# A change to a kernel

A Trainium2 kernel in Tile for eight cores. Each change is traced through the code before it is run; then its result is given, and at the end why.

## The inputs

From the reference program:

~~~python
kernel_name = 'mk_conv_preact_d1_conv_nchw512_2eafdf'
def setup_float32(seed: int = 0):
    np.random.seed(seed)
    _w = jnp.asarray
    def _rec_inputs():
        import jax
        import jax.numpy as jnp
        _gk = jax.random.key(0)
        x = -0.0002928 + 1 * jax.random.normal(jax.random.fold_in(_gk, 1), (8, 512, 32, 32), jnp.float32)
        return x
    x = _rec_inputs()
    def _L0_conv_setup():
        import jax, jax.numpy as jnp
        import numpy as np
        B, C1, C2, N, F, HEADS, E = (8, 512, 512, 2, 32, 4, 0.5)
        C = int(C2 * E)
        HD = C // HEADS
        BN_EPS = 0.001
        def conv2d(x, w, pad):
            return jax.lax.conv_general_dilated(x, w, (1, 1), [(pad, pad), (pad, pad)], dimension_numbers=('NCHW', 'OIHW', 'NCHW'))
        def bn_eval(x, p):
            g, b, m, v = p
            s = (g / jnp.sqrt(v + BN_EPS))[:, None, None]
            return (x - m[:, None, None]) * s + b[:, None, None]
        def cbs(x, w, p, pad):
            return jax.nn.silu(bn_eval(conv2d(x, w, pad), p))
        def bot_attention(x, qkv_w, rw, rh):
            b, c, h, w = x.shape
            hw = h * w
            qkv = conv2d(x, qkv_w, 0).reshape(b, 3, HEADS, HD, hw)
            q, k, v = (qkv[:, 0], qkv[:, 1], qkv[:, 2])
            r = (rw + rh).reshape(1, HEADS, HD, hw)
            logits = jnp.einsum('bhdi,bhdj->bhij', q, k + r) * HD ** (-0.5)
            a = jax.nn.softmax(logits, axis=-1)
            out = jnp.einsum('bhij,bhdj->bhdi', a, v)
            return out.reshape(b, c, h, w)
        key = jax.random.key(0)
        ks = iter(jax.random.split(key, 32))
        def nrm(shape, s=0.05):
            return jax.random.normal(next(ks), shape, jnp.float32) * s
        def bnp(cc):
            return jnp.stack([1.0 + 0.1 * jax.random.normal(next(ks), (cc,), jnp.float32), 0.1 * jax.random.normal(next(ks), (cc,), jnp.float32), 0.1 * jax.random.normal(next(ks), (cc,), jnp.float32), 0.5 + jax.random.uniform(next(ks), (cc,), jnp.float32)])
        return {'x': jax.random.normal(next(ks), (B, C1, F, F), jnp.float32), 'cv1_w': nrm((2 * C, C1, 1, 1)), 'cv1_bn': bnp(2 * C), 'cv2_w': nrm((C2, (2 + N) * C, 1, 1)), 'cv2_bn': bnp(C2), 'm_cv1_w': nrm((N, C, C, 3, 3)), 'm_cv1_bn': jnp.stack([bnp(C) for _ in range(N)]), 'm_qkv_w': nrm((N, 3 * C, C, 1, 1)), 'm_rw': jax.random.normal(next(ks), (N, 1, HEADS, HD, 1, F), jnp.float32), 'm_rh': jax.random.normal(next(ks), (N, 1, HEADS, HD, F, 1), jnp.float32), 'm_cv2_w': nrm((N, C, C, 1, 1)), 'm_cv2_bn': jnp.stack([bnp(C) for _ in range(N)])}
    _L0_conv_all = _L0_conv_setup()
    _L0_conv_in = {k: v for k, v in _L0_conv_all.items() if k in ('cv1_w', 'cv1_bn', 'cv2_w', 'cv2_bn', 'm_cv1_w', 'm_cv1_bn', 'm_qkv_w', 'm_rw', 'm_rh', 'm_cv2_w', 'm_cv2_bn', )}
    del _L0_conv_all
    return {
        "x": x,
        "L0_conv_cv1_w": _L0_conv_in["cv1_w"],
        "L0_conv_cv1_bn": _L0_conv_in["cv1_bn"],
        "L0_conv_cv2_w": _L0_conv_in["cv2_w"],
        "L0_conv_cv2_bn": _L0_conv_in["cv2_bn"],
        "L0_conv_m_cv1_w": _L0_conv_in["m_cv1_w"],
        "L0_conv_m_cv1_bn": _L0_conv_in["m_cv1_bn"],
        "L0_conv_m_qkv_w": _L0_conv_in["m_qkv_w"],
        "L0_conv_m_rw": _L0_conv_in["m_rw"],
        "L0_conv_m_rh": _L0_conv_in["m_rh"],
        "L0_conv_m_cv2_w": _L0_conv_in["m_cv2_w"],
        "L0_conv_m_cv2_bn": _L0_conv_in["m_cv2_bn"],
    }
def setup_inputs():
    return {k: jnp.asarray(v).astype(jnp.bfloat16) for k, v in setup_float32(0).items()}
~~~

## The kernel

This version passes the check below.

~~~python
from contextlib import ExitStack
import concourse.bass as bass
from concourse import mybir
from concourse.libnrt import PhysicalAddress
from concourse.masks import make_identity
from concourse.replica_groups import get_dma_mask_from_physical, logical_to_physical_core_id
BF = mybir.dt.bfloat16
F32 = mybir.dt.float32
ACT = mybir.ActivationFunctionType
ALU = mybir.AluOpType
ENG = mybir.EngineType
GROUPS = [list(range(8))]
def input_shard_spec():
    mesh = ("core_a", "core_b", "hbm")
    return {
        "x": (mesh, None, None, None),
        "L0_conv_m_cv1_w": ("core_a", "core_b", "hbm", None, None),
        "L0_conv_m_qkv_w": ("core_a", "core_b", "hbm", None, None),
        "L0_conv_m_cv2_w": ("core_a", "core_b", "hbm", None, None),
        "L0_conv_cv2_w": (("core_a", "core_b"), "hbm", None, None),
    }
def kernel(tc, ins, outs):
    with ExitStack() as es:
        K(tc, ins, outs[0], es).run()
class K:
    def __init__(self, tc, ins, out, es):
        self.tc, self.nc, self.ins, self.out, self.es = tc, tc.nc, ins, out, es
        pool = lambda name, bufs, **k: es.enter_context(tc.tile_pool(name=name, bufs=bufs, **k))
        self.cp = pool("cp", 1)
        self.pp = pool("pp", 2)
        PS = bass.MemoryType.PSUM
        self.psS = pool("psS", 2, space=PS)
        self.psA = pool("psA", 1, space=PS)
        self.psM = pool("psM", 3, space=PS)
        self.dr = pool("dr", 1, space=bass.MemoryType.DRAM)
    def pS(self, dt=F32, shape=(128, 2, 512)):
        return self.psS.tile(list(shape), dt, name="pS", tag="pS")
    def pA(self):
        return self.psA.tile([128, 4, 65], F32, name="pA", tag="pA")
    def pA_warm(self):
        return self.psA.tile([128, 512], F32, name="pA", tag="pA")
    def pM(self, dt=F32, shape=(128, 512)):
        return self.psM.tile(list(shape), dt, name="pM", tag="pM")
    def load(self):
        nc, cp, ins = self.nc, self.cp, self.ins
        self.x_sb = cp.tile([128, 4, 1024], BF, name="x_sb")
        xv = ins["x"][0].rearrange("(t p) h w -> p t (h w)", p=128)
        self.m1n = m1n = cp.tile([128, 1152], BF, name="m1n", tag="v", bufs=2)
        self.w1n = w1n = cp.tile([128, 4, 512], BF, name="w1n", tag="q", bufs=2)
        self.qkn = qkn = cp.tile([128, 3, 128], BF, name="qkn")
        self.m2n = m2n = cp.tile([128, 128], BF, name="m2n")
        self.c2n = c2n = cp.tile([128, 512], BF, name="c2n", tag="ship", bufs=2)
        self.bnn = bnn = cp.tile([64, 128], BF, name="bnn")
        self.rw = cp.tile([128, 2, 2, 32], BF, name="rw")
        self.rh = cp.tile([128, 2, 2, 32], BF, name="rh")
        nc.sync.dma_start(m1n[:], ins["L0_conv_m_cv1_w"][0].rearrange("o i a b -> o (i a b)"))
        for t in range(4):
            (nc.sync if t % 2 else nc.scalar).dma_start(self.x_sb[:, t], xv[:, t])
        nc.scalar.dma_start(w1n[:], ins["L0_conv_cv1_w"].rearrange("(t p) i a b -> p t (i a b)", p=128))
        nc.sync.dma_start(bnn[0:16], ins["L0_conv_cv1_bn"].rearrange("k (t p) -> (k t) p", p=128))
        nc.sync.dma_start(bnn[16:32], ins["L0_conv_cv2_bn"].rearrange("k (t p) -> (k t) p", p=128))
        nc.sync.dma_start(bnn[32:48], ins["L0_conv_m_cv1_bn"].rearrange("n k (t p) -> (n k t) p", p=128))
        nc.sync.dma_start(bnn[48:64], ins["L0_conv_m_cv2_bn"].rearrange("n k (t p) -> (n k t) p", p=128))
        nc.sync.dma_start(qkn[:], ins["L0_conv_m_qkv_w"][0].rearrange("(j o) i a b -> o j (i a b)", j=3))
        nc.sync.dma_start(m2n[:], ins["L0_conv_m_cv2_w"][0].rearrange("o i a b -> o (i a b)"))
        nc.sync.dma_start(c2n[:], ins["L0_conv_cv2_w"].rearrange("o i a b -> o (i a b)"))
        for n in range(2):
            nc.sync.dma_start(self.rw[:, n], ins["L0_conv_m_rw"][n].rearrange("z (t e) d a b -> (z e d) t (a b)", e=2))
            nc.sync.dma_start(self.rh[:, n], ins["L0_conv_m_rh"][n].rearrange("z (t e) d a b -> (z e d) t (a b)", e=2))
    def warm(self, n):
        for _ in range(n):
            self.nc.tensor.matmul(self.wps[:], self.wz[:, 0:128], self.wz[:], start=True, stop=True)
    def constants(self):
        nc, cp = self.nc, self.cp
        self.RC = cp.tile([128, 64], F32, name="RC")
        self.nrc = 0
        self.late = []
        self.step = 0
        self.ones = cp.tile([128, 16], BF, name="ones")
        nc.vector.memset(self.ones[:], 1.0)
        self.wz = cp.tile([128, 512], BF, name="wz", tag="z")
        nc.vector.memset(self.wz[:], 0.0)
        self.wps = self.pA_warm()
        self.ident = ident = cp.tile([128, 128], BF, name="ident")
        make_identity(nc, ident[:])
        self.gm = gm = cp.tile([128, 128], F32, name="gm", tag="ship", bufs=2)
        nc.gpsimd.memset(gm[:], 1.0 / 16.0)
        gm3 = gm[:].rearrange("p (a b) -> p a b", b=16)
        nc.gpsimd.affine_select(out=gm3, in_=gm3, compare_op=ALU.is_ge, fill=0.0, base=0,
                                pattern=[[-16, 8], [0, 16]], channel_multiplier=1)
        nc.gpsimd.affine_select(out=gm3, in_=gm3, compare_op=ALU.is_ge, fill=0.0, base=15,
                                pattern=[[16, 8], [0, 16]], channel_multiplier=-1)
        self.eps = cp.tile([128, 2], F32, name="eps")
        nc.vector.memset(self.eps[:, 0:1], 1e-5)
        nc.vector.memset(self.eps[:, 1:2], 1e-3)
        self.tiny = cp.tile([128, 1], F32, name="tiny")
        nc.scalar.activation(self.tiny[:], self.eps[:, 0:1], ACT.Sqrt)
        for y in self.yp:
            for r in (0, 33):
                nc.gpsimd.memset(y[:, :, r, :], 0.0)
                nc.gpsimd.memset(y[:, :, 1:33, r], 0.0)
        self.y0 = cp.tile([128, 2, 1024], BF, name="y0")
    def bn_transpose(self):
        self.pbn = self.pS(BF, (128, 64))
        self.nc.tensor.transpose(self.pbn[:], self.bnn[:], self.ident[0:64, 0:64])
    def bn_gather(self):
        nc, cp, pbn = self.nc, self.cp, self.pbn
        self.prm = prm = cp.tile([128, 4, 16], F32, name="prm")
        nc.vector.tensor_copy(prm[:, :, 0:8].rearrange("p k (a t) -> p a k t", a=2),
                              pbn[:, 0:32].rearrange("p (a k t) -> p a k t", a=2, k=4))
        for i in range(2):
            nc.vector.tensor_copy(prm[:, :, 8 + 4 * i:12 + 4 * i].rearrange("p k (n t) -> p n k t", n=2),
                                  pbn[:, 32 + 16 * i:48 + 16 * i].rearrange("p (n k t) -> p n k t", n=2, k=4))
        self.bnt = cp.tile([128, 16], F32, name="bntmp")
        nc.scalar.activation(self.bnt[:], prm[:, 3], ACT.Sqrt, bias=self.eps[:, 1:2])
    def bn_params(self):
        nc, cp = self.nc, self.cp
        g, b, m, v = (self.prm[:, k] for k in range(4))
        self.hs = hs = cp.tile([128, 16], F32, name="hs")
        self.hb = hb = cp.tile([128, 16], F32, name="hb")
        self.fs = fs = cp.tile([128, 16], F32, name="fs")
        self.fb = fb = cp.tile([128, 16], F32, name="fb")
        tmp = self.bnt
        nc.vector.reciprocal(tmp[:], tmp[:])
        nc.vector.tensor_tensor(fs[:], tmp[:], g, op=ALU.mult)
        nc.vector.tensor_tensor(tmp[:], fs[:], m, op=ALU.mult)
        nc.vector.tensor_tensor(fb[:], b, tmp[:], op=ALU.subtract)
        self.ns = ns = cp.tile([128, 16], F32, name="ns")
        nc.gpsimd.tensor_scalar(hs[:], fs[:], 0.5, 0.0, op0=ALU.mult, op1=ALU.add)
        nc.gpsimd.tensor_scalar(ns[:], fs[:], -0.5, 0.0, op0=ALU.mult, op1=ALU.add)
        nc.gpsimd.tensor_scalar(hb[:], fb[:], 0.5, 0.0, op0=ALU.mult, op1=ALU.add)
    def wino_weights(self):
        nc, pp = self.nc, self.pp
        w = self.m1n[:].rearrange("o (i a b) -> o b a i", a=3, b=3)
        t = pp.tile([128, 3, 128], F32, name="P", tag="P", bufs=5)
        self.u12 = u = pp.tile([128, 2, 3, 128], BF, name="P", tag="P", bufs=5)
        nc.gpsimd.tensor_tensor(t[:], w[:, 0], w[:, 2], op=ALU.add)
        nc.gpsimd.tensor_tensor(u[:, 0], t[:], w[:, 1], op=ALU.add)
        nc.gpsimd.tensor_tensor(u[:, 1], t[:], w[:, 1], op=ALU.subtract)
    def prep_weights(self, i):
        nc = self.nc
        if i == 0:
            w = self.m1n[:].rearrange("o (i a b) -> o b a i", a=3, b=3)
            blocks = [w[:, b, a] for b in (0, 2) for a in range(3)]
        elif i == 1:
            blocks = [self.u12[:, b, a] for b in range(2) for a in range(3)]
        else:
            blocks = [self.qkn[:, j] for j in range(3)] + [self.m2n[:]] + [self.c2n[:, 128 * k:128 * k + 128] for k in range(4)]
        nb = len(blocks)
        pw = self.pS(BF, (128, 16, 128))
        for b in range(nb):
            nc.tensor.transpose(pw[:, b], blocks[b], self.ident[:])
        if i == 1:
            nc.scalar.mul(self.mine[i], pw[:, 0:nb], 0.5)
        else:
            nc.scalar.copy(self.mine[i], pw[:, 0:nb])
    def send_weights(self, i):
        cc, every = self.cc, self.every
        inc = cc.remote_dma_broadcast_einops(every[i][:], self.mine[i].rearrange("p a b -> p (a b)"),
                                             remote_sem=cc.sems[i], repeat="R p f -> S p R f")
        return inc
    def w_conv(self, n, kt, j, dy, m):
        i, half = (0, j // 3) if j in (0, 3) else (1, j - 1)
        c = 128 * (3 * half + dy)
        return self.every[i][:, 4 * n + 2 * m + kt, c:c + 128]
    def w_qk(self, n, kt, j, m):
        ot = 2 * j + m
        return self.every[2][:, 4 * n + 2 * (ot // 3) + kt, 128 * (ot % 3):128 * (ot % 3) + 128]
    def w_v(self, n, kt):
        return self.every[2][:, 4 * n + 2 + kt, 128:384]
    def w_m2(self, n, kt, m):
        return self.every[2][:, 4 * n + 2 * m + kt, 384:512]
    def w_c2(self, kt, m):
        c = 512 + 128 * (kt % 4)
        return self.every[2][:, 2 * m + kt // 4, c:c + 128]
    def cv1_weights(self, kt):
        nc = self.nc
        pw = self.pM(BF, (128, 512))
        for ot in range(4):
            nc.tensor.transpose(pw[:, 128 * ot:128 * ot + 128], self.w1n[:, ot, 128 * kt:128 * kt + 128], self.ident[:])
        nc.scalar.copy(self.w1T[:, kt], pw[:])
    def gn_stats(self):
        nc, cp, x_sb = self.nc, self.cp, self.x_sb
        st = cp.tile([128, 3, 2, 6], F32, name="st")
        self.mv = mv = cp.tile([128, 4, 2], F32, name="mv")
        junk = cp.tile([128, 1024], BF, name="junk", tag="rr")
        self.sq = sq = cp.tile([128, 4], F32, name="sq")
        for t in (0, 1, 2):
            for h in range(2):
                nc.vector.bn_stats(st[:, t, h], x_sb[:, t, 512 * h:512 * h + 512])
            nc.vector.bn_aggr(mv[:, t], st[:, t].rearrange("p a b -> p (a b)"))
        nc.scalar.activation(junk[:], x_sb[:, 3], ACT.Identity, scale=1.0 / 1024, accum_out=mv[:, 3, 0:1])
        nc.scalar.activation(junk[:], x_sb[:, 3], ACT.Square, scale=1.0 / 32, accum_out=mv[:, 3, 1:2])
        nc.vector.tensor_mul(sq[:, 0:3], mv[:, 0:3, 0], mv[:, 0:3, 0])
        nc.vector.tensor_add(mv[:, 0:3, 1], mv[:, 0:3, 1], sq[:, 0:3])
    def gn_groups_mm(self):
        mv = self.mv
        self.pg = pg = self.pS(F32, (128, 4, 2))
        self.nc.tensor.matmul(pg[:].rearrange("p a b -> p (a b)"), self.gm[:], mv[:].rearrange("p a b -> p (a b)"), start=True, stop=True)
    def gn_groups(self):
        nc, cp = self.nc, self.cp
        sq, pg = self.sq, self.pg
        gst = cp.tile([128, 4, 2], F32, name="gst")
        self.gsc = gsc = cp.tile([128, 4], F32, name="gsc")
        self.gbi = gbi = cp.tile([128, 4], F32, name="gbi")
        nc.vector.tensor_copy(gst[:], pg[:])
        nc.vector.tensor_mul(sq[:], gst[:, :, 0], gst[:, :, 0])
        nc.vector.tensor_sub(gsc[:], gst[:, :, 1], sq[:])
        nc.scalar.activation(gsc[:], gsc[:], ACT.Sqrt, bias=self.eps[:, 0:1])
        self.bn_gather()
        nc.vector.reciprocal(gsc[:], gsc[:])
        nc.vector.scalar_tensor_tensor(gbi[:], gst[:, :, 0], -1.0, gsc[:], op0=ALU.mult, op1=ALU.mult)
    def gn_apply(self):
        nc = self.nc
        gsc, gbi = self.gsc, self.gbi
        self.xn = self.cp.tile([128, 4, 1024], BF, name="xn", tag="xn")
        for t in range(4):
            nc.vector.tensor_scalar(self.xn[:, t], self.x_sb[:, t], gsc[:, t:t + 1], gbi[:, t:t + 1], op0=ALU.mult, op1=ALU.add)
    def silu_act(self, dst, p, slot, key=None, folded=False):
        sc, bi = (2.0, 0.0) if folded else (self.fs[:, slot:slot + 1], self.fb[:, slot:slot + 1])
        self.nc.scalar.activation(dst, p, ACT.Silu, bias=bi, scale=sc)
    def silu(self, dst, p, slot, key=None, folded=False, slow=False):
        nc = self.nc
        n = 1
        for s in p.shape[1:]:
            n *= s
        self.flush(3)
        T = self.pp.tile([128, 512], F32, name="T", tag="T", bufs=5)
        v = lambda t: t[:, 0:n] if len(dst.shape) == 2 else t[:, 0:n].rearrange("p (r w) -> p r w", w=32)
        h = p
        if not folded:
            H = self.pp.tile([128, 512], F32, name="H", tag="H", bufs=4)
            nc.vector.tensor_scalar(H[:, 0:n], p, self.hs[:, slot:slot + 1], self.hb[:, slot:slot + 1], op0=ALU.mult, op1=ALU.add)
            h = v(H)
        stages = [lambda: nc.scalar.activation(T[:, 0:n], p if folded else H[:, 0:n], ACT.Tanh),
                  lambda: nc.vector.scalar_tensor_tensor(dst, v(T), 1.0, h, op0=ALU.add, op1=ALU.mult)]
        self.push(key, stages, slow)
    def silu2(self, dst, p, slot, extra, key=None, act=False, pool=False, part=None, slow=False):
        nc = self.nc
        Z = self.pp.tile([128, 2, 256], BF, name="Z", tag="Z", bufs=2)
        z = Z[:] if len(dst.shape) == 3 else Z[:].rearrange("p k (r w) -> p k r w", w=32)
        if act:
            for m in range(2):
                nc.scalar.activation(Z[:, m], p[:, m], ACT.Silu, bias=self.fb[:, slot + m:slot + m + 1], scale=self.fs[:, slot + m:slot + m + 1])
            nc.vector.tensor_tensor(dst, extra, z, op=ALU.add)
            return
        self.flush(3)
        T = self.pp.tile([128, 512], F32, name="T", tag="T", bufs=5)
        H = self.pp.tile([128, 512], F32, name="H", tag="H", bufs=4)
        for m in range(2):
            sc, bi = self.hs[:, slot + m:slot + m + 1], self.hb[:, slot + m:slot + m + 1]
            if part is None:
                nc.vector.tensor_scalar(H[:, 256 * m:256 * m + 256], p[:, m], sc, bi, op0=ALU.mult, op1=ALU.add)
            else:
                nc.vector.scalar_tensor_tensor(H[:, 256 * m:256 * m + 256], p[:, m], sc, part[:, m], op0=ALU.mult, op1=ALU.add)
        def finish():
            nc.vector.scalar_tensor_tensor(Z[:].rearrange("p k f -> p (k f)"), T[:], 1.0, H[:], op0=ALU.add, op1=ALU.mult)
            (nc.gpsimd if pool else nc.vector).tensor_tensor(dst, extra, z, op=ALU.add)
        self.push(key, [lambda: nc.scalar.activation(T[:], H[:], ACT.Tanh), finish], slow)
    def push(self, key, stages, slow):
        if not slow:
            stages.pop(0)()
        self.late.append((key, self.step, stages))
    def flush(self, keep=0):
        while len(self.late) > keep:
            for f in self.late.pop(0)[2]:
                f()
    def need(self, *keys):
        for x in self.late:
            if x[0] in keys:
                for f in x[2]:
                    f()
        self.late = [x for x in self.late if x[0] not in keys]
    def age(self):
        for x in self.late:
            if x[1] < self.step:
                x[2].pop(0)()
        self.late = [x for x in self.late if x[2]]
    def inner(self, i, k, r0, nr):
        return self.yp[i][:, k, 1 + r0:1 + r0 + nr, 1:33]
    def cv1(self, m, h):
        nc = self.nc
        p = self.pM()[:] if m < 2 or h else self.pS()[:, 0]
        for kt in range(4):
            nc.tensor.matmul(p, self.w1T[:, kt, 128 * m:128 * m + 128], self.xn[:, kt, 512 * h:512 * h + 512],
                             start=kt == 0, stop=kt == 3)
        if m < 2:
            self.silu(self.y0[:, m, 512 * h:512 * h + 512], p, m, key=f"c{h}", slow=True)
        else:
            self.silu_act(self.inner(0, m - 2, 16 * h, 16), p.rearrange("p (r w) -> p r w", w=32), m)
    def vtrans(self, n, r0, nr, kt=slice(0, 2), eng=("v", "v", "g", "g")):
        self.need(*(f"y{b}" for b in range(max(r0 - 1, 0) // 8, (r0 + nr - 2) // 8 + 1)))
        e = {"v": self.nc.vector, "g": self.nc.gpsimd}
        y = self.yp[n]
        d = [y[:, kt, r0:r0 + nr, k:k + 31:2] for k in range(4)]
        for g, j, x0, x1, op in zip(eng, (1, 2, 0, 3), (1, 2, 0, 1), (2, 1, 2, 3), (ALU.add,) + (ALU.subtract,) * 3):
            e[g].tensor_tensor(self.V[:, kt, j, r0:r0 + nr], d[x0], d[x1], op=op)
    def conv_half(self, c, pair):
        nc, pp = self.nc, self.pp
        n, m, r0, nr, silu = c["arg"]
        k = 16 * nr
        slot = 8 + 2 * n + m
        sc, nsc, bi = (t[:, slot:slot + 1] for t in (self.hs, self.ns, self.hb))
        p = c[pair] = self.pM()[:]
        for half, j in enumerate(pair):
            i = 0
            for kt in range(2):
                for dy in range(3):
                    nc.tensor.matmul(p[:, half * k:half * k + k], self.w_conv(n, kt, j, dy, m), self.V[:, kt, j, dy + r0:dy + r0 + nr],
                                     start=i == 0, stop=i == 5)
                    i += 1
        if pair == (1, 2):
            C = pp.tile([128, 256], F32, name="C", tag="C")
            T = c["T"] = pp.tile([128, 512], F32, name="T", tag="T", bufs=5)
            ev, od = (T[:, 0:2 * k].rearrange("p (a b) -> p b a", b=2)[:, i] for i in range(2))
            nc.vector.tensor_scalar(C[:, 0:k], p[:, 0:k], sc, bi, op0=ALU.mult, op1=ALU.add)
            nc.vector.scalar_tensor_tensor(ev, p[:, k:2 * k], sc, C[:, 0:k], op0=ALU.mult, op1=ALU.add)
            nc.vector.scalar_tensor_tensor(od, p[:, k:2 * k], nsc, C[:, 0:k], op0=ALU.mult, op1=ALU.add)
        if len(c) == 4:
            T, p = c["T"], c[0, 3]
            ev, od = (T[:, 0:2 * k].rearrange("p (a b) -> p b a", b=2)[:, i] for i in range(2))
            nc.vector.scalar_tensor_tensor(ev, p[:, 0:k], sc, ev, op0=ALU.mult, op1=ALU.add)
            nc.vector.scalar_tensor_tensor(od, p[:, k:2 * k], nsc, od, op0=ALU.mult, op1=ALU.add)
            silu(self.z[:, m, 32 * r0:32 * (r0 + nr)], T[:, 0:2 * k], slot, key="z", folded=True)
    def conv(self, n, m, r0, nr, silu):
        c = {"arg": (n, m, r0, nr, silu)}
        self.conv_half(c, (1, 2))
        self.conv_half(c, (0, 3))
    def new_z(self):
        self.z = self.cp.tile([128, 2, 1024], BF, name="z", tag="z")
    def new_part(self):
        self.part = self.cp.tile([128, 4, 4, 256], BF, name="part", tag="xn")
    def layer_tiles(self, n):
        cp, nc = self.cp, self.nc
        self.q = cp.tile([128, 2, 1024], BF, name="q", tag="q", bufs=2)
        self.kr = cp.tile([128, 2, 1024], BF, name="kr", tag="kr", bufs=2)
        self.v = cp.tile([128, 8, 4, 65], BF, name="v", tag="v", bufs=2)
        self.rr = cp.tile([128, 2, 32, 32], BF, name="rr", tag="rr")
        nc.gpsimd.memset(self.v[:, :, :, 64:65], 1.0)
        for k in range(2):
            nc.gpsimd.tensor_tensor(self.rr[:, k], self.rw[:, n, k].unsqueeze(1).to_broadcast([128, 32, 32]),
                                    self.rh[:, n, k].unsqueeze(2).to_broadcast([128, 32, 32]), op=ALU.add)
    def qk(self, n, h, j, m, act=False):
        self.need("z")
        nc = self.nc
        if n == 1 and self.new:
            (self.q, self.kr, self.v), self.new = self.new, None
        hs = slice(512 * h, 512 * h + 512)
        p = self.pM()
        for kt in range(2):
            nc.tensor.matmul(p[:], self.w_qk(n, kt, j, m), self.z[:, kt, hs], start=kt == 0, stop=kt == 1)
        if j == 1:
            nc.vector.tensor_tensor(self.kr[:, m, hs], p[:], self.rr[:, m].rearrange("p a b -> p (a b)")[:, hs], op=ALU.add)
        elif act:
            nc.scalar.copy(self.q[:, m, hs], p[:])
        else:
            nc.vector.tensor_copy(self.q[:, m, hs], p[:])
    def vproj(self, n, h, jg, act=False):
        self.need("z")
        nc = self.nc
        p = self.pM(F32, (128, 2, 256))
        j0 = 4 * h + 2 * jg
        for jj in range(2):
            for kt in range(2):
                nc.tensor.matmul(p[:, jj], self.z[:, kt, 128 * (j0 + jj):128 * (j0 + jj) + 128], self.w_v(n, kt),
                                 start=kt == 0, stop=kt == 1)
        (nc.scalar.copy if act else nc.vector.tensor_copy)(self.v[:, j0:j0 + 2, :, 0:64], p[:].rearrange("p a (h d) -> p a h d", d=64))
    def S(self, b, hp, u):
        nc = self.nc
        s = self.pS()
        for w in range(2):
            jt = 2 * u + w
            for e in range(2):
                nc.tensor.matmul(s[:, e, 256 * w:256 * w + 256], self.kr[64 * e:64 * e + 64, hp, 128 * jt:128 * jt + 128],
                                 self.q[64 * e:64 * e + 64, hp, 256 * b:256 * b + 256], start=True, stop=True)
        key = (b, hp, u // 2)
        if u % 2 == 0:
            self.P[key] = self.pp.tile([128, 2, 2, 512], BF, name="P", tag="P", bufs=5)
        nc.scalar.activation(self.P[key][:, u % 2], s[:], ACT.Exp, scale=0.125)
    def AV(self, b, hp, u):
        nc = self.nc
        if u == 0:
            self.a = self.pA()
        a, P = self.a, self.P[(b, hp, u // 2)]
        for w in range(2):
            jt = 2 * u + w
            for e in range(2):
                for it in range(2):
                    g, c = 2 * e + it, 256 * w + 128 * it
                    nc.tensor.matmul(a[:, g], P[:, u % 2, e, c:c + 128], self.v[:, jt, 2 * hp + e],
                                     start=jt == 0 and g == 0, stop=jt == 7 and g == 3)
        if u == 3:
            if hp == 0:
                self.P[(b,)] = self.pp.tile([128, 2, 256], BF, name="o", tag="o")
            rc = self.RC[:, self.nrc:self.nrc + 4]
            self.nrc += 4
            nc.vector.reciprocal(rc, a[:, :, 64])
            ov = self.P[(b,)][:, :, 128 * hp:128 * hp + 128].rearrange("p t (e d) -> p e t d", d=64)
            av = a[:, :, 0:64].rearrange("p (e t) d -> p e t d", e=2)
            rv = rc.rearrange("p (e t) -> p e t", e=2).unsqueeze(3).to_broadcast([128, 2, 2, 64])
            nc.vector.tensor_tensor(ov, av, rv, op=ALU.mult)
    def proj_t(self, b, act=False):
        nc = self.nc
        c0, nn = self.blocks[b]
        o = self.P[(b,)]
        ao = self.P[(b,)] = self.pp.tile([128, 2, 256], BF, name="a", tag="a")
        pt = self.pM(BF, (128, 2, 256))
        for ct in range(2):
            for it in range(nn // 128):
                nc.tensor.transpose(pt[:, ct, 128 * it:128 * it + 128], o[:, it, 128 * ct:128 * ct + 128], self.ident[:])
        (nc.scalar.copy if act else nc.vector.tensor_copy)(ao[:], pt[:])
    def proj_m(self, n, b, last=False, pool=False):
        nc = self.nc
        c0, nn = self.blocks[b]
        r0, nr = c0 // 32, nn // 32
        if n == 1 and b == 0:
            self.y3 = self.cp.tile([128, 2, 1024], BF, name="y3", tag="z")
        p = self.pM(F32, (128, 2, 256))
        for m in range(2):
            for kt in range(2):
                nc.tensor.matmul(p[:, m], self.w_m2(n, kt, m), self.P[(b,)][:, kt, 0:nn], start=kt == 0, stop=kt == 1)
        dst = self.yp[1][:, :, 1 + r0:1 + r0 + nr, 1:33] if n == 0 else self.y3[:, :, c0:c0 + nn].rearrange("p k (r w) -> p k r w", w=32)
        self.silu2(dst, p, 12 + 2 * n, self.yp[n][:, :, 1 + r0:1 + r0 + nr, 1:33], key=f"w{b}" if n else f"y{b}", act=last, pool=pool)
    def cv2_rhs(self, kt, c0, nn):
        if kt < 2:
            return self.y0[:, kt, c0:c0 + nn]
        if kt < 6:
            return self.inner((kt - 2) // 2, kt % 2, c0 // 32, nn // 32)
        return self.y3[:, kt - 6, c0:c0 + nn]
    def cv2_part(self, b, k):
        self.need(f"c{b // 2}", f"y{b}")
        nc = self.nc
        c0, nn = self.blocks[b]
        p = self.pM(F32, (128, 2, 256))
        for m in range(2):
            for kt in range(6):
                nc.tensor.matmul(p[:, m], self.w_c2(kt, 2 * k + m), self.cv2_rhs(kt, c0, nn), start=kt == 0, stop=kt == 5)
        if b == 3:
            nc.vector.tensor_copy(self.part[:, b, 2 * k:2 * k + 2], p[:])
            return
        for m in range(2):
            slot = 4 + 2 * k + m
            nc.vector.tensor_scalar(self.part[:, b, 2 * k + m], p[:, m], self.hs[:, slot:slot + 1], self.hb[:, slot:slot + 1],
                                    op0=ALU.mult, op1=ALU.add)
    def cv2(self, b, k, act=False, part=False, pool=True):
        self.need(f"c{b // 2}", f"y{b}", f"w{b}")
        nc = self.nc
        if k == 0:
            self.ship_sb[b] = self.cp.tile([128, 4, 256], BF, name="ship", tag="ship", bufs=2)
        c0, nn = self.blocks[b]
        p = self.pM(F32, (128, 2, 256))
        raw = part and b == 3
        if raw:
            nc.tensor.matmul(p[:].rearrange("p k f -> p (k f)"), self.ident[:], self.part[:, b, 2 * k:2 * k + 2].rearrange("p k f -> p (k f)"),
                             start=True, stop=False)
        for m in range(2):
            for kt in range(6 if part else 0, 8):
                nc.tensor.matmul(p[:, m], self.w_c2(kt, 2 * k + m), self.cv2_rhs(kt, c0, nn), start=kt == (6 if part and not raw else 0), stop=kt == 7 and (m == 1 or not raw))
        self.silu2(self.ship_sb[b][:, 2 * k:2 * k + 2], p, 4 + 2 * k, self.x_sb[:, 2 * k:2 * k + 2, c0:c0 + nn], key=f"out{b}{k}", act=act, pool=pool, slow=pool and b > 0,
                   part=self.part[:, b, 2 * k:2 * k + 2] if part and not raw else None)
    def ship(self, b, m0, m1, sem):
        self.need(*(f"out{b}{k}" for k in range(m0 // 2, m1 // 2)))
        tc, nc, cc = self.tc, self.nc, self.cc
        c0, nn = self.blocks[b]
        phys = logical_to_physical_core_id
        total = sum(get_dma_mask_from_physical(phys(r), phys(0)).bit_count() for r in range(1, 8))
        ov = self.out.rearrange("r (t p) h w -> p r t (h w)", p=128)
        gat = self.gat[b]
        f0, f1 = m0 * nn, m1 * nn
        sb = self.ship_sb[b]
        for arm in tc.SwitchCoreId([ENG.Pool, ENG.SP], n=128):
            r = arm.logical % 8
            if r:
                tgt = phys(arm.logical - r)
                pa = PhysicalAddress.from_phys(tgt, node_id=arm.pa.node_id)
                cc.remote_dma(gat[r - 1][:, f0:f1] if b < 1 else gat[:, r - 1, f0:f1], sb[:, m0:m1].rearrange("p t f -> p (t f)"), remote_sem=sem, pid=pa.pnc, routing_id=pa.rid,
                              dma_engine_mask=get_dma_mask_from_physical(arm.pa.phys, tgt))
            else:
                cols = slice(c0, c0 + nn)
                nc.sync.dma_start(ov[:, 0, m0:m1, cols], sb[:, m0:m1])
                gv = gat[:].rearrange("r p f -> p r f") if b < 1 else gat[:]
                cc.wait_inc(sem, total, acquire=[gat[:, :, f0:f1]])
                for m in range(m0, m1):
                    nc.sync.dma_start(ov[:, 1:8, m, cols], gv[:, :, m * nn:m * nn + nn])
    def run(self):
        tc, nc, cp = self.tc, self.nc, self.cp
        self.every = [cp.tile([128, 8, n * 128], BF, name=f"every{i}") for i, n in enumerate((6, 6, 8))]
        self.V = cp.tile([128, 2, 4, 34, 16], BF, name="V")
        mine = cp.tile([128, 20, 128], BF, name="mine", tag="kr", bufs=2)
        self.mine = [mine[:, 0:6], mine[:, 6:12], mine[:, 12:20]]
        self.flags = cp.tile([16, 8, 1], F32, name="flags")
        self.gat = [self.dr.tile([7, 128, 1024], BF, name=f"gat{b}") for b in range(1)] + [cp.tile([128, 7, 1024], BF, name=f"gat{b}") for b in range(1, 4)]
        self.blocks = [(256 * b, 256) for b in range(4)]
        self.yp = [cp.tile([128, 2, 34, 34], BF, name=f"yp{i}") for i in range(2)]
        order = {ENG.Pool, ENG.SP, ENG.PE}
        with ExitStack() as es:
            with tc.manual_schedule(engines=order | {ENG.Activation, ENG.DVE}):
                self.load()
                self.cc = es.enter_context(tc.collective(
                    replica_groups=GROUPS, sems=10,
                    shared_outs=[e[:] for e in self.every] + [g[:] for g in self.gat] + [self.flags[:]]))
                self.start()
            with tc.manual_schedule(engines=order | {ENG.Activation, ENG.DVE}):
                self.run_layers()
        unsafe = self.nc.values_load(self.any_flag[0:1, 0:1])
        with tc.If(unsafe != 0):
            with tc.collective(replica_groups=GROUPS, sems=5, shared_outs=[g[:] for g in self.gat]) as self.cc:
                self.redo()
    def start(self):
        nc, cc = self.nc, self.cc
        self.constants()
        self.w1T = self.cp.tile([128, 4, 512], BF, name="w1T", tag="v", bufs=2)
        self.warm(7)
        self.wino_weights()
        self.prep_weights(0)
        incs = [self.send_weights(0)]
        self.gn_stats()
        self.warm(5)
        self.prep_weights(1)
        self.gn_groups_mm()
        incs.append(self.send_weights(1))
        self.bn_transpose()
        self.gn_groups()
        for kt in range(4):
            self.cv1_weights(kt)
        nc.scalar.activation(self.tiny[:], self.bnt[:, 0:1], ACT.Silu)
        self.gn_apply()
        self.warm(3)
        self.bn_params()
        for m in (2, 3):
            for h in range(2):
                self.cv1(m, h)
                kt = slice(m - 2, m - 1)
                if h == 0:
                    self.vtrans(0, 0, 17, kt, "vvvg")
                else:
                    self.vtrans(0, 17, 17, kt, "vvgg" if m == 2 else "vvvg")
        self.prep_weights(2)
        incs.append(self.send_weights(2))
        self.layer_tiles(0)
        for i in range(3):
            cc.wait_inc(cc.sems[i], incs[i], acquire=[self.every[i][:]])
    def check_sums(self):
        nc, cp, cc = self.nc, self.cp, self.cc
        assert self.nrc == 64
        ok = cp.tile([128, 64], F32, name="ok")
        okm = cp.tile([128, 1], BF, name="okm")
        nc.vector.tensor_scalar(ok[:], self.RC[:], 1e-30, 1.0, op0=ALU.is_ge, op1=ALU.mult)
        nc.vector.scalar_tensor_tensor(ok[:], self.RC[:], 1e30, ok[:], op0=ALU.is_le, op1=ALU.mult)
        nc.vector.tensor_reduce(okm[:], ok[:], op=ALU.min, axis=mybir.AxisListType.X)
        p = self.pS(F32, (16, 1))
        nc.tensor.matmul(p[:], self.ones[:], okm[:], start=True, stop=True)
        flag = cp.tile([16, 1], F32, name="flag")
        nc.vector.tensor_scalar(flag[:], p[:], 127.5, 1.0, op0=ALU.is_lt, op1=ALU.mult)
        inc = cc.remote_dma_broadcast_einops(self.flags[:], flag[:], remote_sem=cc.sems[8], repeat="R p f -> S p R f")
        cc.wait_inc(cc.sems[8], inc, acquire=[self.flags[:]])
        self.any_flag = cp.tile([16, 1], mybir.dt.int32, name="any_flag")
        nc.vector.tensor_reduce(self.any_flag[:], self.flags[:, :, 0], op=ALU.max, axis=mybir.AxisListType.X)
    def attend_max(self, b):
        nc, pp = self.nc, self.pp
        c0, nn = self.blocks[b]
        o = self.P[(b,)] = pp.tile([128, nn // 128, 256], BF, name="o", tag="o")
        for h in range(4):
            hp, e = h // 2, h % 2
            rows = slice(64 * e, 64 * e + 64)
            for it in range(nn // 128):
                s = self.pS()
                for j in range(2):
                    nc.tensor.matmul(s[:, j], self.q[rows, hp, c0 + 128 * it:c0 + 128 * it + 128],
                                     self.kr[rows, hp, 512 * j:512 * j + 512], start=True, stop=True)
                mx = pp.tile([128, 1], F32, name="mx", tag="mx")
                sm = pp.tile([128, 1], F32, name="sm", tag="sm")
                nc.vector.tensor_reduce(mx[:], s[:].rearrange("p a b -> p (a b)"), op=ALU.max, axis=mybir.AxisListType.X)
                nc.vector.tensor_scalar(mx[:], mx[:], -0.125, 0.0, op0=ALU.mult, op1=ALU.add)
                w = pp.tile([128, 1024], BF, name="P", tag="P", bufs=5)
                wt = pp.tile([128, 8, 128], BF, name="P", tag="P", bufs=5)
                nc.scalar.activation(w[:], s[:].rearrange("p a b -> p (a b)"), ACT.Exp, bias=mx[:], scale=0.125, accum_out=sm[:])
                pt = self.pM(BF, (128, 8, 128))
                for jt in range(8):
                    nc.tensor.transpose(pt[:, jt], w[:, 128 * jt:128 * jt + 128], self.ident[:])
                nc.vector.tensor_copy(wt[:], pt[:])
                a = self.pA()
                for jt in range(8):
                    nc.tensor.matmul(a[:, 0, 0:64], wt[:, jt], self.v[:, jt, h, 0:64], start=jt == 0, stop=jt == 7)
                nc.vector.reciprocal(sm[:], sm[:])
                nc.vector.tensor_scalar(o[:, it, 64 * h:64 * h + 64], a[:, 0, 0:64], sm[:], 0.0, op0=ALU.mult, op1=ALU.add)
    def redo(self):
        self.cc.wait_entry_barrier(synchronizes=[g[:] for g in self.gat])
        for n in range(2):
            self.layer_tiles(n)
            self.P = {}
            self.new_z()
            self.vtrans(n, 0, 34)
            for m in range(2):
                for r0 in (0, 16):
                    self.conv(n, m, r0, 16, self.silu)
            for h in range(2):
                for m in range(2):
                    self.qk(n, h, 0, m)
                    self.qk(n, h, 1, m)
                    self.vproj(n, h, m)
            for b in range(4):
                self.attend_max(b)
                self.proj_t(b)
                self.proj_m(n, b)
        for b in range(4):
            for k in range(2):
                self.cv2(b, k)
            self.ship(b, 0, 4, self.cc.sems[b])
    ORDER = [(b, hp, w) for w in (0, 2) for b in (0, 1) for hp in (0, 1)] + [(b, hp, w) for b in (2, 3) for hp in (0, 1) for w in (0, 2)]
    AVS = {4: [(0, 0, 0)], 5: [(0, 0, 2), (0, 1, 0)], 6: [(0, 1, 2), (1, 0, 0)], 7: [(1, 0, 2), (1, 1, 0)], 8: [(1, 1, 2)]}
    AVS.update({9 + i: [(2 + i // 4, i // 2 % 2, 2 * (i % 2))] for i in range(8)})
    def steps(self, i0, i1, fill):
        for i in range(i0, i1):
            self.step += 1
            avs = list(self.AVS.get(i, ()))
            todo = list(fill.get(i, ())) + ["a"] * 2
            if "S0" not in todo:
                todo[0:0] = ["S0", "S1"]
            for f in todo:
                if f in ("S0", "S1"):
                    if i < 16:
                        b, hp, u = self.ORDER[i]
                        self.S(b, hp, u + (f == "S1"))
                    if f == "S1":
                        self.age()
                elif f != "a":
                    f()
                elif avs:
                    b, hp, u = avs.pop(0)
                    self.AV(b, hp, u)
                    self.AV(b, hp, u + 1)
    def next_layer(self, n):
        old = self.q, self.kr, self.v
        self.layer_tiles(n)
        self.new = self.q, self.kr, self.v
        self.q, self.kr, self.v = old
    def run_layers(self):
        cc, cp = self.cc, self.cp
        L = lambda f, *a, **k: (lambda: f(*a, **k))
        QK, VP, T, M = (lambda *a, f=f, **k: L(f, *a, **k) for f in (self.qk, self.vproj, self.proj_t, self.proj_m))
        CV1, PART, CV2, VT = (lambda *a, f=f, **k: L(f, *a, **k) for f in (self.cv1, self.cv2_part, self.cv2, self.vtrans))
        SHIP = lambda b: L(self.ship, b, 0, 4, cc.sems[3 + b])
        HALF = lambda k: L(self.ship, 2, 2 * k, 2 * k + 2, cc.sems[(5, 9)[k]])
        def XY(n, m, r0, nr):
            c = {"arg": (n, m, r0, nr, self.silu)}
            return L(self.conv_half, c, (1, 2)), L(self.conv_half, c, (0, 3))
        self.new_z()
        self.P = {}
        self.conv(0, 0, 0, 16, self.silu_act)
        self.conv(0, 1, 0, 16, self.silu_act)
        X0, Y0 = XY(0, 0, 16, 16)
        X1, Y1 = XY(0, 1, 16, 16)
        U0, W0 = XY(1, 0, 0, 15)
        U1, W1 = XY(1, 1, 0, 15)
        E0, F0 = XY(1, 0, 15, 8)
        E1, F1 = XY(1, 1, 15, 8)
        X0()
        self.qk(0, 0, 1, 0)
        self.qk(0, 0, 0, 0, act=True)
        a, s0, s1 = "a", "S0", "S1"
        self.steps(0, 17, {
            0: [QK(0, 0, 1, 1), QK(0, 0, 0, 1), Y0],
            1: [X1, VP(0, 0, 0)],
            2: [Y1],
            3: [CV1(0, 0), VP(0, 0, 1), QK(0, 1, 1, 0), QK(0, 1, 1, 1)],
            4: [a, VP(0, 1, 0), VP(0, 1, 1), QK(0, 1, 0, 0)],
            5: [a, QK(0, 1, 0, 1), a],
            6: [a, CV1(1, 0), T(0), a],
            7: [a, M(0, 0), a],
            8: [a, CV1(0, 1), T(1)],
            9: [s0, M(0, 1), s1, a, CV1(1, 1)],
            10: [VT(1, 0, 17, eng="vvgg"), a, L(self.next_layer, 1), self.new_part, PART(0, 0), self.new_z, U0],
            11: [a, W0],
            12: [a, U1, T(2, act=True)],
            13: [s0, M(0, 2), s1, a, W1, VT(1, 17, 8, eng="vvgg")],
            14: [a, PART(0, 1), E0],
            15: [F0, a, E1, F1],
            16: [a, PART(2, 0), T(3), QK(1, 0, 1, 0), QK(1, 0, 0, 0, act=True)]})
        self.ship_sb = {}
        old, self.P = self.P, {}
        def last_proj():
            new, self.P = self.P, old
            self.proj_m(0, 3)
            self.P = new
        X0, Y0 = XY(1, 0, 23, 9)
        X1, Y1 = XY(1, 1, 23, 9)
        self.steps(0, 17, {
            0: [QK(1, 0, 1, 1), QK(1, 0, 0, 1, act=True), last_proj, VP(1, 0, 0)],
            1: [VT(1, 25, 9, eng="vvgg"), VP(1, 0, 1), PART(2, 1)],
            2: [X0, Y0, X1, Y1],
            3: [PART(3, 0), QK(1, 1, 1, 0), QK(1, 1, 1, 1)],
            4: [a, VP(1, 1, 0), VP(1, 1, 1), QK(1, 1, 0, 0)],
            5: [a, QK(1, 1, 0, 1), a],
            6: [a, PART(3, 1), a, T(0)],
            7: [a, M(1, 0), a],
            8: [a, T(1), CV2(0, 0, part=True)],
            9: [M(1, 1), a, CV2(0, 1, part=True)],
            10: [a, PART(1, 0)],
            11: [SHIP(0), a, CV2(1, 0, part=True)],
            12: [a, CV2(1, 1), T(2, act=True)],
            13: [SHIP(1), s0, M(1, 2), s1, a],
            14: [a, CV2(2, 0, part=True, pool=False)],
            15: [CV2(2, 1, part=True, pool=False), s0, s1, HALF(0), a, HALF(1)],
            16: [a, T(3)]})
        self.proj_m(1, 3, last=True)
        for k in range(2):
            self.cv2(3, k, act=True, part=True, pool=False)
            self.ship(3, 2 * k, 2 * k + 2, cc.sems[6 + k])
        self.check_sums()
~~~

## The check

Each version is built for the chip and then run in the instruction-level simulator with its race detector on. The run must end, and the outputs must be finite and agree with the reference within bounds. A version can fail by a data race, a semaphore race, a deadlock, NaN or inf, wrong values, a read of memory that it has not written, or a refusal by the build. The simulator fills memory that was never written with NaN and refuses most reads of bytes that still belong to an earlier tile. Tile gives a tile its slot at its first write; tiles of one tag take their slots in the order in which the code first writes them, while other ready work may be reordered; a deadlock over slots is found when the kernel is built. The race detector takes semaphore waits and drains, with what follows from them, as order. Queue order serves between TensorE's matmuls and transposes, except in the row-tile case below; on another engine it does not order a compute instruction's write after an earlier compute instruction's read, whatever the distance. It also counts as data races, when nothing orders them, two engines on one PSUM bank and 32-partition quadrant, reads included; two matmuls from different row tiles of one tiling mode into one bank and quadrant; and two Pool instructions in which different Q7 cores both read or both write the same 16 partitions, the cores being counted from each operand's start partition. A wait on an engine's compute instruction covers its earlier compute instructions. Most reads of SBUF or PSUM bytes last written under another tensor's name are refused, padding included.

## Change 1, to the kernel above

~~~diff
--- before.py
+++ after.py
@@ -458,7 +458,8 @@
                 nc.tensor.matmul(p[:, m], self.w_c2(kt, 2 * k + m), self.cv2_rhs(kt, c0, nn), start=kt == (6 if part and not raw else 0), stop=kt == 7 and (m == 1 or not raw))
         self.silu2(self.ship_sb[b][:, 2 * k:2 * k + 2], p, 4 + 2 * k, self.x_sb[:, 2 * k:2 * k + 2, c0:c0 + nn], key=f"out{b}{k}", act=act, pool=pool, slow=pool and b > 0,
                    part=self.part[:, b, 2 * k:2 * k + 2] if part and not raw else None)
-    def ship(self, b, m0, m1, sem):
+    held = []
+    def ship(self, b, m0, m1, sem, hold=False):
         self.need(*(f"out{b}{k}" for k in range(m0 // 2, m1 // 2)))
         tc, nc, cc = self.tc, self.nc, self.cc
         c0, nn = self.blocks[b]
@@ -478,10 +479,15 @@
             else:
                 cols = slice(c0, c0 + nn)
                 nc.sync.dma_start(ov[:, 0, m0:m1, cols], sb[:, m0:m1])
+                parts = self.held + [(m0, m1, sem)]
+                self.held = parts if hold else []
+                if hold:
+                    continue
                 gv = gat[:].rearrange("r p f -> p r f") if b < 1 else gat[:]
-                cc.wait_inc(sem, total, acquire=[gat[:, :, f0:f1]])
-                for m in range(m0, m1):
-                    nc.sync.dma_start(ov[:, 1:8, m, cols], gv[:, :, m * nn:m * nn + nn])
+                for h0, h1, hsem in parts:
+                    cc.wait_inc(hsem, total, acquire=[gat[:, :, h0 * nn:h1 * nn]])
+                    for m in range(h0, h1):
+                        nc.sync.dma_start(ov[:, 1:8, m, cols], gv[:, :, m * nn:m * nn + nn])
     def run(self):
         tc, nc, cp = self.tc, self.nc, self.cp
         self.every = [cp.tile([128, 8, n * 128], BF, name=f"every{i}") for i, n in enumerate((6, 6, 8))]
@@ -699,12 +705,12 @@
             10: [a, PART(1, 0)],
             11: [SHIP(0), a, CV2(1, 0, part=True)],
             12: [a, CV2(1, 1), T(2, act=True)],
-            13: [SHIP(1), s0, M(1, 2), s1, a],
+            13: [SHIP(1), s0, s1, M(1, 2), a],
             14: [a, CV2(2, 0, part=True, pool=False)],
             15: [CV2(2, 1, part=True, pool=False), s0, s1, HALF(0), a, HALF(1)],
             16: [a, T(3)]})
         self.proj_m(1, 3, last=True)
         for k in range(2):
             self.cv2(3, k, act=True, part=True, pool=False)
-            self.ship(3, 2 * k, 2 * k + 2, cc.sems[6 + k])
+            self.ship(3, 2 * k, 2 * k + 2, cc.sems[6 + k], hold=k == 0)
         self.check_sums()
~~~

### Trace

1. The diff in order.
 - A class attribute `held = []` is added, and `ship` gains `hold=False`.
 - In the receiving arm (`r == 0`) of `ship`, `parts` is built from `self.held`, `self.held` is rewritten, and with `hold` the arm leaves by `continue` after its own-block DMA. Otherwise it loops over `parts`, doing one `cc.wait_inc` and the copies from `gat` for each entry.
 - Step 13 of the second `steps` call moves `M(1, 2)` from between `s0` and `s1` to after `s1`. This touches the tags `pS`, `pM`, `T`, `H` and `Z`, and the `late` list.
 - The last loop in `run_layers` passes `hold=k == 0`, touching `cc.sems[6]`, `cc.sems[7]`, `gat[3]` and `out`.

2. The Python state of `held`. `self.held + [...]` makes a new list, so the class-level list is never mutated. For `SHIP(0)`, `SHIP(1)`, `HALF(0)` and `HALF(1)`, `hold` is False and `held` is empty, so `parts` has one entry, the call's own `(m0, m1, sem)`. For `HALF(1)`, `h0*nn:h1*nn` is 512:1024, equal to the old `f0:f1`. Those calls emit what they did before, in every arm, and `redo` calls with `hold` False as well.

3. Indices of the held half. With `b=3`, `nn=256` and k=0, the entry is `(0, 2, sems[6])`: the acquire covers `gat[3][:, :, 0:512]` and the copies read columns 0:256 and 256:512. With k=1 the entry is `(2, 4, sems[7])`: 512:1024, copies m=2 and m=3. `gv` is `gat[:]` because b is 3 in both calls. The geometry agrees with the sending line `gat[:, r - 1, f0:f1]`.

4. The move of `M(1, 2)`. `proj_m(1, 2)` reads `self.P[(2,)]`, written by `T(2, act=True)` in step 12. `S` for index 13 reads `kr` and `q` only, so neither needs the other. `s1` runs `age()`, which pops stages of entries older than step 13. `SHIP(1)` has already run `need("out10", "out11")`. `M` then calls `flush(3)` and pushes `w2` with step 13, and under the old order `age` would not have popped that entry either, since `x[1] < self.step` was false. `w2` is taken by `need` in `CV2(2, 0)` at step 14. The two S matmul groups use `pS` (2 slots) and evacuate by Exp before reuse; `M` uses `pM`. This closes as a change of order among ready work.

5. How many times does the body of the arm loop run at build time? The line is `for arm in tc.SwitchCoreId([ENG.Pool, ENG.SP], n=128)`, with `r = arm.logical % 8` and `phys(arm.logical - r)`. The modulus and the subtracted group base make sense only if `arm.logical` goes past 7, and `n=128` gives the range 0 to 127. So the Python body is traced once per arm, and `r == 0` holds for logical 0, 8, 16, ..., 120: sixteen arms. The old body kept no state from arm to arm. The new body does, in `self.held`.

6. The k=0 call by hand, with `hold` True.
 - Arm 0: `parts = [] + [(0, 2, sems[6])]`, `held` has 1 entry, `continue`.
 - Arm 8: `parts = held + [(0, 2, sems[6])]`, `held` has 2 entries.
 - Arm 64 (the ninth): 9 entries.
 - Arm 120 (the sixteenth): 16 entries, all equal to `(0, 2, sems[6])`.

 Arms with `r` not 0 leave `held` alone. After the loop `held` carries sixteen copies.

7. The k=1 call, with `hold` False.
 - Arm 0: `parts` is the sixteen copies plus `(2, 4, sems[7])`, 17 entries; `held` becomes `[]`. The arm emits sixteen `cc.wait_inc(sems[6], total, ...)`, each followed by two DMAs into the same rows of `out`, then one wait on `sems[7]`.
 - Arm 8: `held` is empty, so only `(2, 4, sems[7])`.
 - Arm 64 and arm 120: the same, so the held half is never waited for or copied there.

 The design intended each receiving arm to hold one entry; no arm has that.

8. What does the receiving core of the simulated group meet? With `GROUPS = [list(range(8))]` the eight cores are logical 0 to 7, and core 0 takes arm 0. The increments on `sems[6]`: each of the seven senders issues one `cc.remote_dma` with `remote_sem=sem` in the k=0 call. Their increments add up to `total`, which is the sum of the mask bit counts over r = 1 to 7. No other line of this collective uses `cc.sems[6]`: `SHIP` uses 3 and 4, `HALF` 5 and 9, k=1 uses 7, `check_sums` 8, the weights 0 to 2. So `sems[6]` receives exactly one `total`.

9. Can sixteen waits on one `total` be met? The body of `wait_inc` is left out. Its name and its arguments (the amount of increase, not a value reached) say that each call waits for a further increase by that amount. On that reading the first wait passes, and the second asks for a second `total` that no sender posts. SP on core 0 then stands for ever, with 15 unmeetable waits before `sems[7]` and before the end of the arm. If instead each call only compared the semaphore with `total`, all sixteen would pass. The same bytes would then be written sixteen times from unchanged `gat` data, giving right values in arm 0 provided Tile orders the repeated writes to `out`.

10. Could the build stop first? Waits in an arm are not a shape or operand fault, the repeated DMAs are the same legal form as the single one, and the senders' arms are unchanged. The added instructions in arm 0 are 15 extra waits and 30 extra DMAs on SP. A builder check of received against expected counts is not shown and cannot be counted on. `check_sums` comes after this switch; its broadcast and wait cannot free SP, since it posts to `sems[8]`.

11. Weighing. The reordered step 13 and the slice arithmetic close. The list kept across arms of one switch does not: arm 0 of the k=1 call waits sixteen times for what is sent once. With an increment-relative wait this stops on every schedule, before the last blocks of `out` are stored. The Trainium skill does not say how this wait counts, which leaves some room for a pass through idempotent waits. The forecast is a hang on core 0.

Verdict before the run: it deadlocks (chance of passing: 22 in 100).

### Result

The version deadlocked.

~~~text
concourse.bass_interp.DeadlockException: Deadlock detected!
 Core 0 deadlocked waiting for Sem107 (collective_6_88), sem=80 is_ge 160 in instruction I-23662
 Core 0 deadlocked waiting for Sem97 (barrier_Pool_Activation_PE_DVE_SP_release), sem=0 is_ge 1 in instruction I-20673
~~~

## Trying a fix

Steps 6 to 8 found it: arm 0 of `ship(3, 2, 4, ..., hold=False)` declares `sems[6]` sixteen times. Core 0's Sem107 holds 80, the one `total`; a copy after the second declaration needs 160. The two `held` lines must run once per call, outside the arm loop.

~~~diff
--- before.py
+++ after.py
@@ -470,4 +470,6 @@
         f0, f1 = m0 * nn, m1 * nn
         sb = self.ship_sb[b]
+        parts = self.held + [(m0, m1, sem)]
+        self.held = parts if hold else []
         for arm in tc.SwitchCoreId([ENG.Pool, ENG.SP], n=128):
             r = arm.logical % 8
@@ -480,6 +482,4 @@
                 cols = slice(c0, c0 + nn)
                 nc.sync.dma_start(ov[:, 0, m0:m1, cols], sb[:, m0:m1])
-                parts = self.held + [(m0, m1, sem)]
-                self.held = parts if hold else []
                 if hold:
                     continue
~~~

The k=0 call now leaves one held entry, and every receiving arm of the k=1 call declares `sems[6]` and `sems[7]` once each, so the awaited count on `sems[6]` is 80. The copies stay disjoint by `m`. The remaining risk is a race that the deadlock hid, from declaring the first half's count in a later switch than its sends, or from the moved `M(1, 2)`. Both look ordered by the declared counts and tile dependencies, so a pass is likely. Chance of passing: 88 in 100.

The patched version passed the check.

The pass confirms that building `parts` once per call leaves counts that the senders can meet, and that `M(1, 2)` after `s1` brings no fault the check finds; the patched version was not run on a chip. The patch cures the fault and gives up no part of the change: the first half is still held for the second call. The simulated group ran arms 0 to 7, so the receiving arms from 8 on were built but not exercised.

## Why change 1 failed

The rule is that `cc.wait_inc` by default executes nothing: it announces a gain, announcements on one semaphore add up, and this core's later reads and writes of the `acquire=` buffers wait for the sum announced so far. It comes from the tools' source. Before the change each arm announced only its own call's half. A chip would be harmed, since no core sends the second `total`: the Trainium skill's page on debugging hangs lists unsatisfiable semaphore waits as a cause.

The trace in hindsight. The forecast of a deadlock was right. Steps 5 to 7 decided it.

Step 4 is false, harmlessly: "`w2` is taken by `need` in `CV2(2, 0)`". At step 14 `S1` comes first, and its `age()` pops that entry.

Step 9 guessed at the left-out `wait_inc`: "each call waits for a further increase" is false; it only announces, and the later reads of `gat` wait. Step 10's "15 extra waits" on SP are likewise 15 extra announcements; its 30 extra DMAs are right. Step 11's "waits sixteen times for what is sent once" has the same slip.

The message settles step 9's doubt: counts add up. Step 7's second fault, arms 8 to 120 losing the held half, is absent from the patched version.

To carry over. When Python state is changed inside a `tc.SwitchCoreId` loop, run the body for every arm that takes the branch. Each entry carried over to one arm adds another announced count that its senders must supply.
